# A change to a kernel

A Trainium2 kernel in raw Bass. Each change is traced through the code before it is run; then its result is given, and at the end why.

## The inputs

From the reference program:

~~~python
kernel_name = 'mk_adaln_d2_jaxref_r8_f7e1dc'
~~~

The reference program's inputs, by name, type and shape:

~~~text
L0_attn_hidden_states: float32 [2, 1024, 256]
L0_attn_in_proj_w: float32 [1024, 256]
L0_attn_conv_w: float32 [512, 4]
L0_attn_conv_b: float32 [512]
L0_attn_x_proj_w: float32 [48, 512]
L0_attn_dt_proj_w: float32 [512, 16]
L0_attn_dt_proj_b: float32 [512]
L0_attn_A_log: float32 [512, 16]
L0_attn_D: float32 [512]
L0_attn_out_proj_w: float32 [256, 512]
L0_ffn_router_w: float32 [8, 256]
L0_ffn_gate_w: float32 [8, 688, 256]
L0_ffn_up_w: float32 [8, 688, 256]
L0_ffn_down_w: float32 [8, 256, 688]
L0_c: float32 [2, 256]
L0_wmod: float32 [256, 1536]
L1_attn_Wq: float32 [3, 256, 256]
L1_attn_Wk: float32 [3, 256, 256]
L1_attn_Wv: float32 [3, 256, 256]
L1_attn_fc_w: float32 [256, 256]
L1_attn_fc_b: float32 [256]
L1_ffn_norm1_w: float32 [256]
L1_ffn_norm2_w: float32 [256]
L1_ffn_wq: float32 [256, 2048]
L1_ffn_wk: float32 [256, 512]
L1_ffn_wv: float32 [256, 512]
L1_ffn_wo: float32 [2048, 256]
L1_ffn_gate_w: float32 [256, 8]
L1_ffn_w1: float32 [8, 256, 512]
L1_ffn_w3: float32 [8, 256, 512]
L1_ffn_w2: float32 [8, 512, 256]
L1_c: float32 [2, 256]
L1_wmod: float32 [256, 1536]
~~~

## The kernel

This version passes the check below. Parts that the changes do not touch are left out, as marked.

~~~python
from contextlib import ExitStack, contextmanager
import numpy as np
import concourse.bass as bass
from concourse import mybir
P = 128
F32 = mybir.dt.float32
BF16 = mybir.dt.bfloat16
F32R = mybir.dt.float32r
I32 = mybir.dt.int32
U32 = mybir.dt.uint32
ALU = mybir.AluOpType
ACT = mybir.ActivationFunctionType
AX_X = mybir.AxisListType.X
B, L, D = 2, 1024, 256
NT = B * L // P
TB = L // P
KC = D // P
EPS = 1e-5
DI, NS, DTR, DC = 512, 16, 16, 4
CD = DI // P
EXP = 8
# ... lines 22 to 25 left out
SA, CA, GA, SB, CB, GB = range(6)
class Own:
    def __init__(self, eng, sem):
        self.eng, self.sem, self.base, self.n = eng, sem, 0, 0
    def mark(self, ins):
        ins.then_inc(self.sem, 1)
# ... lines 32 to 49 left out
def flat(ap):
    return ap.rearrange("p a b -> p (a b)")
# ... lines 52 to 79 left out
def over(ap, n):
    p, d = ap.shape
    return ap.rearrange("p (a d) -> p a d", a=1).to_broadcast([p, n, d])
def modvec(mod, b, which):
    return mod[:, ds(b), ds(which * D, D)].rearrange("p a d -> p (a d)")
def modulation(nc, g, layer, c_in, wmod, first=None):
    ctx = ExitStack()
    with ctx:
        sb = lambda n, s, d=F32: ctx.enter_context(nc.sbuf_tensor(f"m{layer}_{n}", s, d))
        sem = lambda n: ctx.enter_context(nc.semaphore(f"m{layer}_{n}"))
# ... lines 90 to 92 left out
        s_own = sem("own")
# ... lines 94 to 96 left out
        mod, ps = g.mod, g.ps
        block = ctx.enter_context(nc.Block())
        @block.sync
        def _(sp):
            with nc.allow_non_contiguous_dma(reason="256 values"):
# ... lines 102 to 114 left out
        def _(act):
            act.wait_ge(s_in, (layer + 1) * LOADED)
            act.activation(sc[:, :, :], cT[:, :, :], ACT.Silu).then_inc(s_silu, 1)
            act_sqrt(act, g.nrm, g, 1)
            for b in range(B):
                act.wait_ge(s_mm, layer * B + b + 1)
                act.activation(mod[:, b, :], ps[:, 4 * b:4 * b + 3, :].rearrange("p a n -> p (a n)"),
                               ACT.Copy).then_inc(s_raw, 1)
# ... lines 123 to 149 left out
def mamba(nc, g, w_in, conv_w, conv_b, xproj, dtw, dtb, a_log, dskip, w_out):
    ctx = ExitStack()
    with ctx:
        sb = lambda n, s, d=F32: ctx.enter_context(nc.sbuf_tensor(f"mb_{n}", s, d))
        x, mod, ps, ident, nrm = g.x, g.mod, g.ps, g.ident, g.nrm
        def sem(n):
            s = ctx.enter_context(nc.semaphore(f"mb_{n}"))
            g.spent.append(s)
            return s
        st, mean, var, sd, rstd, t_unused = nrm
        BK = B * CD
        NIT = BK * NS
        bb, dg = sb("bb", [P, NS, L]), sb("dg", [P, NS, L])
        ud = sb("ud", [P, 2, 2, L])
        xz, h, dbx, hts = sb("xz", [P, 2, L]), sb("h", [P, 2, L]), sb("dbx", [P, 2, L]), sb("hts", [P, 2, L])
        cw, cb, db, dsk = sb("cw", [P, CD, DC]), sb("cb", [P, CD]), sb("db", [P, CD]), sb("dsk", [P, CD])
        am = sb("am", [P, CD, NS])
        ct = sb("ct", [P, B, TB * NS])
        xn = bb[:, 0:2, :].rearrange("p a (t d) -> p (a t) d", d=D)
# ... lines 169 to 181 stand in the diff
        tmp = h[:, 0, 0:2 * D].rearrange("p (a d) -> p a d", a=2)
        dram = lambda n, s: nc.dram_tensor(f"mb_{n}", s, F32, kind="Internal").ap()
        d_u, d_dt, d_xa, d_z, d_g = (dram(n, [BK, P, L]) for n in ("du", "ddt", "dxa", "dz", "dgat"))
        d_b, d_dg = dram("db_rows", [B, NS, L]), dram("ddiag", [NS, P, L])
        s_in, s_win, s_own, s_am, s_pad = sem("in"), sem("win"), sem("own"), sem("am"), sem("pad")
        s_xn, s_tr, s_ip, s_ev = sem("xn"), sem("tr"), sem("ip"), sem("ev")
        s_tap, s_conv, s_xa, s_z = sem("tap"), sem("conv"), sem("xa"), sem("z")
# ... lines 189 to 196 stand in the diff
        s_skip, s_gated, s_gin, s_op, s_res = sem("skip"), sem("gated"), sem("gin"), sem("op"), sem("res")
# ... lines 198 to 203 stand in the diff
            loads = [(cw[:, :, :], conv_w.rearrange("(k p) n -> p k n", p=P)), (cb[:, :], conv_b), (db[:, :], dtb),
                     (dsk[:, :], dskip), (am[:, :, :], a_log.rearrange("(k p) n -> p k n", p=P)),
# ... lines 206 to 234 stand in the diff
                    sp.wait_ge(s_da, (kk - 1) * NS)
                sp.dma_start(ud[:, kk % 2, 0, :], d_u[kk]).then_inc(s_ud[kk % 2], 16)
                sp.dma_start(ud[:, kk % 2, 1, :], d_dt[kk]).then_inc(s_ud[kk % 2], 16)
            def load_xz(kk):
                if kk > 0:
                    sp.wait_ge(s_gated, kk)
                    sp.dma_start(d_g[kk - 1], xz[:, 0, :]).then_inc(s_gout, 16)
                    sp.wait_ge(s_gout, 16 * kk)
                sp.dma_start(xz[:, 0, :], d_xa[kk]).then_inc(s_xz, 16)
                sp.dma_start(xz[:, 1, :], d_z[kk]).then_inc(s_xz, 16)
            def load_rows(b, q):
                if b > 0:
                    sp.wait_ge(s_dbx, (b * CD - 1) * NS + 2 * q + 2)
                with nc.allow_non_contiguous_dma(reason="one row for all partitions"):
                    sp.dma_start(bb[:, 2 * q:2 * q + 2, :], d_b[b, 2 * q:2 * q + 2, :].rearrange(
                        "(a n) l -> a n l", a=1).to_broadcast([P, 2, L])).then_inc(s_bb[q], 16)
# ... lines 251 to 269 stand in the diff
                if kk == CD:
                    for q in range(NS // 2):
                        load_rows(1, q)
                        load_diag(1, q)
                load_xz(kk)
            last = (BK - 1) * NS
# ... lines 276 to 280 left out
            sp.wait_ge(s_gin, 16 * BK)
        @block.vector
        def _(dve):
            own = Own(dve, s_own)
            dve.memset(xp[:, :, 0:DC - 1], 0.0).then_inc(s_pad, 1)
            def normalised(b):
                if b > 0:
                    dve.wait_ge(s_tr, 4 * b)
                for j in range(TB):
                    c = b * TB + j
                    own.mark(dve.tensor_scalar(xn[:, j, :], x[:, c, :], mean[:, c:c + 1], rstd[:, c:c + 1],
                                               ALU.subtract, ALU.mult))
# ... lines 293 to 333 stand in the diff
                dve.scalar_tensor_tensor(xz[:, 0, :], xz[:, 0, :], dsk[:, kk % CD:kk % CD + 1], pair(3), ALU.mult,
                                         ALU.add).then_inc(s_skip, 1)
                dve.wait_ge(s_skip, kk + 1)
                dve.tensor_tensor(xz[:, 0, :], xz[:, 0, :], xz[:, 1, :], ALU.mult).then_inc(s_gated, 1)
            for at in range(NIT):
                kk, n = at // NS, at % NS
# ... lines 340 to 343 left out
                dve.tensor_tensor_scan(h[:, at % 2, :], pair(at % 2), dbx[:, at % 2, :], 0.0, ALU.mult, ALU.add).then_inc(s_h, 1)
                if n == 1 and kk > 0:
                    gate(kk - 1)
            gate(BK - 1)
# ... lines 348 to 355 left out
        def _(act):
            act.wait_ge(s_in, 16 * 7)
            act.activation(am[:, :, :], am[:, :, :], ACT.Exp).then_inc(s_am, 1)
            act.wait_ge(s_am, 1)
            act.activation(am[:, :, :], am[:, :, :], ACT.Copy, scale=-1.0).then_inc(s_am, 1)
            act.wait_ge(s_pad, 1)
# ... lines 362 to 420 stand in the diff
            def decay(at):
                kk, n = at // NS, at % NS
                if n == 0:
                    act.wait_ge(s_ud[kk % 2], 32 * (kk // 2 + 1))
                if at >= 2:
                    act.wait_ge(s_h, at - 1)
                act.activation(pair(at % 2), ud[:, kk % 2, 1, :], ACT.Exp, scale=am[:, kk % CD, n:n + 1]).then_inc(s_da, 1)
            decay(0)
            decay(1)
            for at in range(NIT):
                for half in range(2):
                    act.wait_ge(s_tp, 2 * at + half + 1)
                    if at >= 2:
                        act.wait_ge(s_y, at - 1)
                    act.activation(hts[:, at % 2, half * 512:(half + 1) * 512], ps[:, 4 + half, :], ACT.Copy).then_inc(s_ht, 1)
                if at + 2 < NIT:
# ... lines 437 to 461 stand in the diff
                    pool.wait_ge(s_ud[kk % 2], 32 * (kk // 2 + 1))
                if kk % CD == 0 and n % 2 == 0:
                    pool.wait_ge(s_bb[n // 2], 16 * (kk // CD + 1))
                if at >= 2:
                    pool.wait_ge(s_h, at - 1)
                pool.tensor_tensor(dbx[:, at % 2, :], ud[:, kk % 2, 0, :], bb[:, n, :], ALU.mult).then_inc(s_dbx, 1)
        @block.tensor
        def _(pe):
            def turned(b):
# ... lines 471 to 526 stand in the diff
                    if at >= 1:
                        pe.wait_ge(s_ht, 2 * (at - 1) + half + 1)
                    for q in range(4):
                        c = (4 * half + q) * P
                        tr = pe.transpose(ps[:, 4 + half, q * P:(q + 1) * P], h[:, at % 2, c:c + P], ident[:, :])
                    tr.then_inc(s_tp, 1)
            def sum_state(at):
                kk, n = at // NS, at % NS
                if n == 0 and kk > 0:
                    pe.wait_ge(s_skip, kk)
                if kk == 0 and n == 0:
                    pe.wait_ge(s_dg, NS)
                if kk == CD and n % 2 == 0:
                    pe.wait_ge(s_dgin[n // 2], 16)
                for half in range(2):
                    pe.wait_ge(s_ht, 2 * at + half + 1)
                    for q in range(4):
                        c = (4 * half + q) * P
                        mm = pe.matmul(ps[:, 6 + half, q * P:(q + 1) * P], hts[:, at % 2, c:c + P], dg[:, n, c:c + P],
                                       start=(n == 0 and q == 0), stop=(n == NS - 1), skip_group_check=True)
# ... lines 547 to 552 left out
            pe.wait_ge(s_gin, 16 * BK)
            pe.wait_ge(s_gated, BK)
# ... lines 555 to 578 left out
def spread(ap, n):
    p, d = ap.shape
    return ap.rearrange("p (d a) -> p d a", a=1).to_broadcast([p, d, n])
MOE_SEMS = ("in", "acc", "rows", "pad", "own", "nrm", "xn", "wt", "cols", "modT", "res", "tr", "xT", "lg", "lgT",
# ... lines 583 to 586 left out
def moe(nc, g, layer, F, router, gate_w, up_w, down_w, hs=None, norm_w=None, out=None):
    ctx = ExitStack()
    with ctx:
        sb = lambda n, s, d=F32: ctx.enter_context(nc.sbuf_tensor(f"e{layer}_{n}", s, d))
        sem = lambda n: g.moe_sems[n]
        x, mod, ps, ident = g.x, g.mod, g.ps, g.ident
# ... lines 593 to 595 left out
        NF = len(FCH)
        FULL = F // P
        HALF = NF // 2
        S = SLOT_TILES
        W = D + EXP
        RING = 4
        NG = NT // 4
        ROWS = B * L
# ... lines 604 to 617 left out
        xT, hT = c([2, KC * P]), c([2, NF * P])
# ... lines 619 to 650 left out
        s_own, s_nrm, s_xn, s_wt = sem("own"), sem("nrm"), sem("xn"), sem("wt")
        s_cols, s_modT, s_res = sem("cols"), sem("modT"), sem("res")
        s_tr, s_xT, s_lg, s_lgT, s_bt = sem("tr"), sem("xT"), sem("lg"), sem("lgT"), sem("bt")
# ... lines 654 to 698 left out
        def _(pool):
            if hs is not None:
                for b in range(B):
# ... lines 702 to 705 left out
                    ins = pool.tensor_tensor(x[:, v, :], x[:, v, :], res[:, v, :], ALU.add)
                ins.then_inc(s_res, 1)
# ... lines 708 to 726 left out
        def _(act):
            act_sqrt(act, nrm, g, 1)
            for r in range(NG):
# ... lines 730 to 734 left out
                for k in range(KC):
                    if hs is None:
                        q = (r // (NG // B)) * 2 * KC + k
                        ins = act.activation(xTg[:, r % 2, k, :], ps[:, 2 * (r % 2) + k, :], ACT.Identity,
                                             bias=modT[:, q + KC:q + KC + 1], scale=modT[:, q:q + 1])
                    else:
                        ins = act.activation(xTg[:, r % 2, k, :], ps[:, 2 * (r % 2) + k, :], ACT.Copy)
                ins.then_inc(s_xT, 1)
                if r >= 1:
# ... lines 744 to 746 left out
                    act.activation(lgT[:, (r - 1) % 2, :], ps[0:EXP, 4 + (r - 1) % 2, :], ACT.Copy).then_inc(s_lgT, 1)
            act.wait_ge(s_lg, NG)
            act.wait_ge(s_bt, NG - 2)
            act.activation(lgT[:, (NG - 1) % 2, :], ps[0:EXP, 4 + (NG - 1) % 2, :], ACT.Copy).then_inc(s_lgT, 1)
            act.wait_ge(s_exd, 1)
            act.activation(ex[:, :], ex[:, :], ACT.Exp).then_inc(s_ex, 1)
# ... lines 753 to 755 left out
            act.activation(v[:, 0, :, :], oht[:, :, :], ACT.Copy, scale=p1).then_inc(s_v0, 1)
            for i in range(S):
# ... lines 758 to 764 left out
                for a in range(2):
                    n = HALF if a == 0 else NF - HALF
                    ins = act.activation(hT[:, i % 2, a * HALF * P:(a * HALF + n) * P], ps[:, 4 + a, 0:n * P], ACT.Copy)
                ins.then_inc(s_hts, 1)
        @block.tensor
        def _(pe):
            if hs is None:
                for b in range(B):
                    for q, which in enumerate((CB, SB)):
                        for k in range(KC):
                            n = (b * 2 + q) * KC + k
                            tr = pe.transpose(ps[:, 6 + n // 4, (n % 4) * P:(n % 4 + 1) * P],
# ... lines 777 to 779 left out
            def turn(r):
# ... lines 781 to 783 left out
                for k in range(KC):
                    for t in range(4):
                        tr = pe.transpose(ps[:, 2 * (r % 2) + k, t * P:(t + 1) * P],
# ... lines 787 to 795 left out
            def back(r):
# ... lines 797 to 799 left out
                for t in range(4):
                    tr = pe.transpose(ps[:, 6, (4 * r + t) * EXP:(4 * r + t + 1) * EXP], lgT[:, r % 2, t * P:(t + 1) * P],
# ... lines 802 to 823 left out
            def turn_x(i):
# ... lines 825 to 827 left out
                for k in range(KC):
                    tr = pe.transpose(ps[:, 7, k * P:(k + 1) * P], xin[:, i % RING, k * P:(k + 1) * P], ident[:, :])
# ... lines 830 to 843 left out
            def turn_h(i):
# ... lines 845 to 847 left out
                for c, (f0, n) in enumerate(FCH):
                    a, col = (0, c) if c < HALF else (1, c - HALF)
                    tr = pe.transpose(ps[0:n, 4 + a, col * P:(col + 1) * P], hh[:, f0:f0 + n], ident[:, :])
# ... lines 851 to 872 left out
        def _(dve):
            own = Own(dve, s_own)
            st, mean, var, sd, rstd, t = nrm
            if hs is None:
                dve_rstd(dve, own, x, nrm, g, 1, False)
                for j in range(NT):
                    ins = dve.tensor_scalar(xn[:, j, 0:D], x[:, j, :], mean[:, j:j + 1], rstd[:, j:j + 1], ALU.subtract, ALU.mult)
# ... lines 880 to 885 left out
            else:
# ... lines 887 to 889 left out
                for j in range(NT):
                    ins = dve.scalar_tensor_tensor(xn[:, j, 0:D], hs[:, j, :], rstd[:, j:j + 1], nwb[:, :], ALU.mult, ALU.mult)
# ... lines 892 to 1007 left out
def attn1(nc, g, wq, wk, wv, fc_w, fc_b):
    ctx = ExitStack()
    with ctx:
        sb = lambda n, s, d=F32: ctx.enter_context(nc.sbuf_tensor(f"a1_{n}", s, d))
        sem = lambda n: ctx.enter_context(nc.semaphore(f"a1_{n}"))
        x, mod, ps, ident = g.x, g.mod, g.ps, g.ident
        SCALE = 1.0 / float(np.sqrt(np.float32(D)))
# ... lines 1015 to 1017 left out
        HI, LO = 0, 1
        THREE = ((HI, HI), (HI, LO), (LO, HI))
        hT = [sb("hT" + half, [P, KC, L], F32R) for half in ("hi", "lo")]
# ... lines 1021 to 1027 left out
        RING = LAG + 1
# ... lines 1029 to 1034 left out
        s_tr, s_hT, s_hl = sem("tr"), sem("hT"), sem("hl")
# ... lines 1036 to 1045 left out
        def pair(i):
            return flat(ps[:, 2 * i:2 * i + 2, :])
# ... lines 1048 to 1253 left out
def attn2(nc, g, hs, norm_w, wq, wk, wv, wo):
    ctx = ExitStack()
    with ctx:
        sb = lambda n, s, d=F32: ctx.enter_context(nc.sbuf_tensor(f"a2_{n}", s, d))
        sem = lambda n: ctx.enter_context(nc.semaphore(f"a2_{n}"))
        x, mod, ps, ident = g.x, g.mod, g.ps, g.ident
        SCALE = 1.0 / float(np.sqrt(HD))
# ... lines 1261 to 1268 left out
        HI, LO = 0, 1
        hT, wh, qT, kT, v, eT = ([
# ... lines 1271 to 1286 left out
        def pair(i, w=L, p=slice(0, P)):
            return flat(ps[p, 2 * i:2 * i + 2, :])[:, 0:w]
# ... lines 1289 to 1317 left out
        steps = sequence()
# ... lines 1319 to 1328 left out
        bank = {x: (4, 5, 7)[r % 3] for r, x in enumerate(ring)}
# ... lines 1330 to 1344 left out
        def _(dve):
# ... lines 1346 to 1360 left out
            with dve.Fori(0, B) as b, own.turn(b, B, KV * (REP * TB + TB)):
                for j in range(TB):
                    c = b * TB + j
                    ins = dve.scalar_tensor_tensor(xn[:, j, :], flat(hs[:, ds(c), :]), rstd[:, ds(c)], nwb[:, :], ALU.mult, ALU.mult)
# ... lines 1365 to 1383 left out
                def body(kv, follows):
# ... lines 1385 to 1403 left out
                    for what, i, h in steps:
# ... lines 1405 to 1430 left out
                        elif what == "out":
                            hj = flat(hs[:, ds(b * TB + i), :])
                            dve.wait_ge(s["wo"], it * TB + i + 1)
                            dve.tensor_tensor(hj, ps[:, bank[what, i, h], 0:D], hj, ALU.add).then_inc(s["hs"], 1)
# ... lines 1435 to 1468 left out
        def _(act):
            act.sem_inc(s["v"], 1)
            act_sqrt(act, nrm, g, 1)
            act_sqrt(act, nrm, g, 2)
            with act.Fori(0, B) as b:
                def high_weights(it, c):
                    at = (slice(None), slice(None), slice(c * WPIECE, (c + 1) * WPIECE))
                    act.wait_ge(s["w"], (it + 1) * 48)
                    act.activation(wh[HI][at], w_s[at], ACT.Copy).then_inc(s["whigh"], 1)
                for c in range(WPIECES):
                    high_weights(b * KV, c)
                for q in range(4):
                    act.wait_ge(s["tr"], b * 4 + q + 1)
                    act.activation(hT[HI][:, q // 2, (q % 2) * 512:(q % 2) * 512 + 512], ps[:, q, :], ACT.Copy).then_inc(s["hT"], 1)
                def high(it, i):
                    act.wait_ge(s["sum"], it * NPROJ + i + 1)
                    act.activation(qT[HI][:, i, :] if i < REP else kT[HI][:, :], r1[:, i % 2, :], ACT.Copy).then_inc(s["high"], 1)
                for i in range(NPROJ):
                    high(b * KV, i)
                def body(kv, follows):
                    it = b * KV + kv
                    act.wait_ge(s["unit"], it * UNITS + NPROJ + 1)
                    act.activation(flat(v[HI][:, :, :]), pair(NPROJ % 2), ACT.Copy).then_inc(s["v"], 1)
                    def exponentials(i, h):
# ... lines 1493 to 1497 left out
                        act.activation(e[:, i % 2, h, 0:(i + 1) * P], pair(n % 2, (i + 1) * P), ACT.Exp, bias=nb[:, q:q + 1],
                                       scale=SCALE, accum_out=sm[:, q:q + 1]).then_inc(s["e"], 1)
                    for what, i, h in act_steps:
# ... lines 1501 to 1506 left out
                        elif what == "turn":
                            k = i * (i + 1) // 2 + h
                            act.wait_ge(s["tp"], it * BLOCKS + k + 1)
                            act.activation(eT[HI][:, k % 3, :], ps[:, bank[what, i, h], :], ACT.Copy).then_inc(s["eT"], 1)
                        elif what == "value" and h == i:
# ... lines 1512 to 1514 left out
                            act.activation(ao[:, i % 2, :, :].rearrange("p a b -> p (a b)"), ps[:, 6, :], ACT.Copy).then_inc(s["ao"], 1)
                key_heads(act, b, body)
        @block.tensor
        def _(pe):
            pe.wait_ge(s["cst"], 1)
            with pe.Fori(0, B) as b:
                pe.wait_ge(s["xn"], b + 1)
                pe.wait_ge(s["hs"], 1 + b * KV * TB)
                for q in range(4):
                    for j in range(4):
                        tr = pe.transpose(ps[:, q, j * P:(j + 1) * P],
                                          xn[:, 4 * (q % 2) + j, (q // 2) * P:(q // 2 + 1) * P], ident[:, :])
                    tr.then_inc(s["tr"], 1)
# ... lines 1528 to 1540 left out
                def project_values(it):
                    pe.wait_ge(s["rot"], it * NPROJ + NPROJ - 1)
                    for j in range(TB):
                        for k in range(KC):
                            for x_, y_ in THREE:
                                mm = pe.matmul(ps[:, 2 * (NPROJ % 2) + j // 4, (j % 4) * P:(j % 4 + 1) * P],
                                               hT[x_][:, k, j * P:(j + 1) * P], wh[y_][:, k, NPROJ * HD:WC],
# ... lines 1548 to 1552 left out
                def body(kv, follows):
# ... lines 1554 to 1556 left out
                    def scores(i, h):
# ... lines 1558 to 1560 left out
                        elif i == 0 and h == 1:
# ... lines 1562 to 1584 left out
                    for what, i, j in steps:
                        if what == "score":
                            scores(i, j)
                        elif what in ("split", "weights"):
                            continue
                        elif what == "project":
                            if follows and i == NPROJ:
                                project_values(it + 1)
                            elif follows:
# ... lines 1594 to 1596 left out
                        elif what == "turn":
# ... lines 1598 to 1601 left out
                            for h in range(REP):
                                tr = pe.transpose(ps[:, bank[what, i, j], h * P:(h + 1) * P], e[:, i % 2, h, j * P:(j + 1) * P], ident[:, :])
                            tr.then_inc(s["tp"], 1)
                        elif what == "value":
# ... lines 1606 to 1614 left out
                        else:
                            pe.wait_ge(s["ao"], it * TB + i + 1)
                            ring_free(ring.index((what, i, j)))
                            for h in range(REP):
                                mm = pe.matmul(ps[:, bank[what, i, j], 0:D], ao[:, i % 2, h, :], flat(wo_s[:, ds(kv * REP + h), :]),
# ... lines 1620 to 1625 left out
def program(nc, d, out):
    g = Shared()
    ctx = ExitStack()
    with ctx:
        g.x = ctx.enter_context(nc.sbuf_tensor("x", [P, NT, D], F32))
        g.mod = ctx.enter_context(nc.sbuf_tensor("mod", [P, B, 6 * D], F32))
        g.ident = ctx.enter_context(nc.sbuf_tensor("ident", [P, P], F32))
        g.ps = ctx.enter_context(nc.psum_tensor("ps", [P, 8, 512], F32))
        g.s_var, g.s_sd = (ctx.enter_context(nc.semaphore(n)) for n in ("var", "sd"))
# ... lines 1635 to 1641 stand in the diff
        g.nrm = norm_buffers(lambda n, s: ctx.enter_context(nc.sbuf_tensor(n, s, F32)), "n")
        g.d = d
        def first(sp, s):
            sp.dma_start(g.x[:, :, :], d["hidden"].rearrange("(j p) d -> p j d", p=P)).then_inc(s, 16)
            sp.dma_start(g.ident[:, :], d["ident"]).then_inc(s, 16)
# ... lines 1647 to 1653 left out
        with hsctx:
            hs = hsctx.enter_context(nc.sbuf_tensor("hs", [P, NT, D], F32))
            attn2(nc, g, hs, d["n1"], d["wq"], d["wk"], d["wv"], d["wo"])
            moe(nc, g, 1, 512, d["router1"], d["g1"], d["u1"], d["d1"], hs, d["n2"], out)
def kernel(**inputs):
# ... lines 1659 to 1663 left out
    xp = a["L0_attn_x_proj_w"]
    pad16 = np.zeros((16, DI), np.float32)
    host = {
        "hidden": T(a["L0_attn_hidden_states"].reshape(B * L, D)),
        "ident": np.eye(P, dtype=np.float32),
        "c0": T(a["L0_c"]), "wmod0": T(a["L0_wmod"]), "c1": T(a["L1_c"]), "wmod1": T(a["L1_wmod"]),
        "w_in": T(a["L0_attn_in_proj_w"].T), "conv_w": T(a["L0_attn_conv_w"]), "conv_b": chunked(a["L0_attn_conv_b"]),
        "xproj": T(np.concatenate([xp[:DTR], pad16, xp[DTR + NS:], pad16, xp[DTR:DTR + NS]], 0).T), "dtw": T(a["L0_attn_dt_proj_w"].T),
# ... lines 1672 to 1679 left out
    ang = (k(L, dtype=np.float32)[:, None] * freq[None, :]).T
    host.update({
# ... lines 1682 to 1685 left out
        "moec": np.concatenate([
            (k(P)[:, None] < k(P)[None, :]).astype(np.float32), np.ones((P, P), np.float32),
            wide(k(P) % NT > 0), wide(k(P)), wide(k(SLOT_TILES)), wide(EXP - k(EXP)), wide(row16), wide(k(NT)),
            (k(P) + 1).astype(np.float32).reshape(P, 1), (B * L + 1 + k(P)).astype(np.float32).reshape(P, 1)], 1),
# ... lines 1690 to 1701 left out
    out = nc.dram_tensor("out_x", (B * L, D), F32, kind="ExternalOutput").ap()
    program(nc, d, out)
    r = _run(nc, [{f"in_{k}": v for k, v in host.items()}], core_ids=[0])
    return r.results[0]["out_x"].reshape(B, L, D)
~~~

## The check

Each version is built for the chip and then run in the instruction-level simulator with its race detector on. The run must end, and the outputs must be finite and agree with the reference within bounds. A version can fail by a data race, a semaphore race, a deadlock, NaN or inf, wrong values, a read of memory that it has not written, or a refusal by the build. The simulator fills memory that was never written with NaN and refuses most reads of bytes that still belong to an earlier tile. The race detector takes semaphore waits and drains, with what follows from them, as order. Queue order serves between TensorE's matmuls and transposes, except in the row-tile case below; on another engine it does not order a compute instruction's write after an earlier compute instruction's read, whatever the distance. It also counts as data races, when nothing orders them, two engines on one PSUM bank and 32-partition quadrant, reads included; two matmuls from different row tiles of one tiling mode into one bank and quadrant; and two Pool instructions in which different Q7 cores both read or both write the same 16 partitions, the cores being counted from each operand's start partition. A wait on an engine's compute instruction covers its earlier compute instructions. Most reads of SBUF or PSUM bytes last written under another tensor's name are refused, padding included.

## Change 1, to the kernel above

~~~diff
--- before.py
+++ after.py
@@ -169,13 +169,14 @@
         hT = [bb[:, 2:4, :], bb[:, 4:6, :]]
         win = bb[:, 6:8, :]
         xa = [bb[:, 8:12, :], bb[:, 12:16, :]]
-        dtv, abs_v = bb[:, 0:4, :], bb[:, 4:8, :]
+        dtv, abs_v = [bb[:, 0:4, :], bb[:, 4:8, :]], [dg[:, 12:16, :], bb[:, 8:12, :]]
+        zeros = dg[:, NS - 1, :]
         words = ud[:, :, :, :].rearrange("p a b l -> p (a b l)")
         XPW = L + DC - 1
         xp = words[:, 0:2 * XPW].rearrange("p (a l) -> p a l", a=2)
         wx = words[:, 2 * L + 64:2 * L + 64 + CD * 80].rearrange("p (k n) -> p k n", k=CD)
         wdt = words[0:DTR, 3 * L:3 * L + DI]
-        xc, zr, ur, dgr = h[:, :, :], xz[:, :, :], dbx[:, :, :], h[:, :, :]
+        xc, zr, ur = h[:, :, :], xz[:, :, :], dbx[:, :, :]
         xd = [hts[0:80, 0, :], hts[0:80, 1, :]]
         gt = [[bb[:, k, :] for k in range(CD)], [bb[:, 4 + k, :] for k in range(CD - 1)] + [xz[:, 0, :]]]
         wout = bb[:, 7, :].rearrange("p (k n) -> p k n", k=CD)
@@ -189,8 +190,8 @@
         s_dbl, s_xd, s_ctp, s_ct, s_dg = sem("dbl"), sem("xd"), sem("ctp"), sem("ct"), sem("dg")
         s_dt, s_abs, s_exp, s_log, s_sp, s_u = sem("dt"), sem("abs"), sem("exp"), sem("log"), sem("sp"), sem("u")
         s_zout, s_uout = [sem("zout0"), sem("zout1")], [sem("uout0"), sem("uout1")]
-        s_xaout, s_dtout, s_bout = sem("xaout"), [sem("dtout0"), sem("dtout1")], sem("bout")
-        s_dgout = g.dgout_sems
+        s_xaout, s_dtout, s_bout = [sem("xaout0"), sem("xaout1")], [sem("dtout0"), sem("dtout1")], sem("bout")
+        s_zero, s_zfill, s_dgout, s_relu = sem("zero"), sem("zfill"), sem("dgout"), sem("relu")
         s_ud, s_xz, s_gout = [sem("ud0"), sem("ud1")], sem("xz"), sem("gout")
         s_bb, s_dgin = [sem(f"bb{q}") for q in range(NS // 2)], [sem(f"dgin{q}") for q in range(NS // 2)]
         s_da, s_dbx, s_h, s_tp, s_ht, s_y = sem("da"), sem("dbx"), sem("h"), sem("tp"), sem("ht"), sem("y")
@@ -198,6 +199,8 @@
         block = ctx.enter_context(nc.Block())
         def pair(i):
             return flat(ps[:, 2 * i:2 * i + 2, :])
+        def dt_pair(b, k):
+            return 2 if b == 1 and k % 2 else 3
         @block.sync
         def _(sp):
             sp.dma_start(win, w_in.rearrange("(k p) n -> p k n", p=P)).then_inc(s_win, 16)
@@ -206,29 +209,41 @@
                      (wx, xproj.rearrange("(k p) n -> p k n", p=P)), (wdt, dtw)]
             for dst, src in loads:
                 sp.dma_start(dst, src).then_inc(s_in, 16)
+            sp.wait_ge(s_zero, 1)
+            sp.dma_start(d_dg.rearrange("n p l -> p n l"), over(zeros, NS)).then_inc(s_zfill, 16)
             def spill_z(b, k):
                 sp.wait_ge(s_z, 2 * (b * CD + k) + 2)
                 sp.dma_start(d_z[b * CD + k], zr[:, k % 2, :]).then_inc(s_zout[k % 2], 16)
             def spill_xa(b, k):
                 sp.wait_ge(s_xa, b * CD + k + 1)
-                sp.dma_start(d_xa[b * CD + k], xa[b][:, k, :]).then_inc(s_xaout, 16)
-            for k in range(CD):
-                spill_z(0, k)
+                sp.dma_start(d_xa[b * CD + k], xa[b][:, k, :]).then_inc(s_xaout[b], 16)
+            def spill_rows(b):
+                sp.wait_ge(s_xd, b + 1)
+                sp.dma_start(d_b[b], xd[b][64:80, :]).then_inc(s_bout, 16)
+            def spill_steps(b, k):
+                sp.wait_ge(s_sp, b * CD + k + 1)
+                sp.dma_start(d_dt[b * CD + k], dtv[b][:, k, :]).then_inc(s_dtout[b], 16)
+                sp.wait_ge(s_u, b * CD + k + 1)
+                sp.dma_start(d_u[b * CD + k], ur[:, k % 2, :]).then_inc(s_uout[k % 2], 16)
             for k in range(CD):
                 spill_xa(0, k)
             for k in range(CD):
-                spill_z(1, k)
+                spill_z(0, k)
+            spill_rows(0)
             for k in range(CD):
                 spill_xa(1, k)
-            for b in range(B):
-                sp.wait_ge(s_xd, b + 1)
-                sp.dma_start(d_b[b], xd[b][64:80, :]).then_inc(s_bout, 16)
-            for b in range(B):
-                for k in range(CD):
-                    sp.wait_ge(s_sp, b * CD + k + 1)
-                    sp.dma_start(d_dt[b * CD + k], dtv[:, k, :]).then_inc(s_dtout[b], 16)
-                    sp.wait_ge(s_u, b * CD + k + 1)
-                    sp.dma_start(d_u[b * CD + k], ur[:, k % 2, :]).then_inc(s_uout[k % 2], 16)
+            spill_z(1, 0)
+            for k in range(CD):
+                spill_steps(0, k)
+            for k in range(1, CD):
+                spill_z(1, k)
+            spill_rows(1)
+            flat_dg = d_dg.rearrange("n p l -> n (p l)")
+            sp.wait_ge(s_zfill, 16)
+            with nc.allow_non_contiguous_dma(reason="only the diagonals"):
+                for q in range(TB):
+                    sp.dma_start(flat_dg[:, q * P:q * P + (P - 1) * (L + 1) + 1:L + 1],
+                                 xd[1][32:48, q * P:(q + 1) * P]).then_inc(s_dgout, 16)
             def load_ud(kk):
                 if kk >= 2:
                     sp.wait_ge(s_dbx, (kk - 1) * NS)
@@ -251,19 +266,28 @@
             def load_diag(b, q):
                 sp.wait_ge(s_y, (b * CD - 1) * NS + 2 * q + 2)
                 sp.dma_start(dg[:, 2 * q:2 * q + 2, :], d_dg[2 * q:2 * q + 2].rearrange("n p l -> p n l")).then_inc(s_dgin[q], 16)
+            sp.wait_ge(s_dtout[0], 16 * CD)
             for q in range(2):
-                sp.wait_ge(s_dtout[q], 16 * CD)
+                sp.wait_ge(s_uout[q], 16 * CD // 2)
+            load_ud(0)
+            sp.wait_ge(s_bout, 16 * B)
+            load_rows(0, 0)
+            load_rows(0, 1)
+            for k in range(CD):
+                spill_steps(1, k)
+            for b in range(B):
+                sp.wait_ge(s_xaout[b], 16 * CD)
+            for q in (4, 5, 6, 7):
+                load_rows(0, q)
+            sp.wait_ge(s_dtout[1], 16 * CD)
+            for q in (2, 3):
+                load_rows(0, q)
+            for q in range(2):
                 sp.wait_ge(s_uout[q], 16 * CD)
                 sp.wait_ge(s_zout[q], 16 * CD)
-            sp.wait_ge(s_xaout, 16 * BK)
-            sp.wait_ge(s_bout, 16 * B)
-            load_ud(0)
-            for q in range(NS // 2):
-                load_rows(0, q)
             load_ud(1)
             load_xz(0)
-            for q in range(2):
-                sp.wait_ge(s_dgout[q], 16 * NS // 2)
+            sp.wait_ge(s_dgout, 16 * TB)
             for kk in range(1, BK):
                 if kk + 1 < BK:
                     load_ud(kk + 1)
@@ -293,41 +317,58 @@
                 own.wait()
                 own(dve.tensor_tensor(xn, xn, over(mod[:, b, CA * D:(CA + 1) * D], TB), ALU.mult))
                 dve.tensor_tensor(xn, xn, over(mod[:, b, SA * D:(SA + 1) * D], TB), ALU.add).then_inc(s_xn, 1)
-            def conv(b):
-                for k in range(CD):
-                    dve.wait_ge(s_tap, b * CD + k + 1)
-                    for tap in range(DC - 1):
-                        ins = dve.scalar_tensor_tensor(xc[:, k % 2, :], xp[:, k % 2, tap:tap + L], cw[:, k, tap:tap + 1],
-                                                       xc[:, k % 2, :], ALU.mult, ALU.add)
-                        if tap < DC - 2:
-                            own(ins)
-                        else:
-                            ins.then_inc(s_conv, 1)
+            def conv(b, k):
+                dve.wait_ge(s_tap, b * CD + k + 1)
+                for tap in range(DC - 1):
+                    ins = dve.scalar_tensor_tensor(xc[:, k % 2, :], xp[:, k % 2, tap:tap + L], cw[:, k, tap:tap + 1],
+                                                   xc[:, k % 2, :], ALU.mult, ALU.add)
+                    if tap < DC - 2:
+                        own(ins)
+                    else:
+                        ins.then_inc(s_conv, 1)
             def split_xd(b):
                 dve.wait_ge(s_dbl, b + 1)
-                dve.tensor_copy(xd[b], flat(ps[0:80, 2 * b:2 * b + 2, :])).then_inc(s_xd, 1)
+                dve.tensor_copy(xd[b], flat(ps[0:80, 4:6, :])).then_inc(s_xd, 1)
             def columns(b):
                 dve.wait_ge(s_ctp, b + 1)
-                dve.tensor_copy(ct[:, b, :], ps[:, 2 * b, 0:TB * NS]).then_inc(s_ct, 1)
-            def steps(b):
-                for k in range(CD):
-                    i = b * CD + k
-                    dve.wait_ge(s_log, i + 1)
-                    own(dve.tensor_tensor(dtv[:, k, :], dtv[:, k, :], abs_v[:, k, :], ALU.add))
-                    dve.sem_inc(s_sp, 1)
-                    if i >= 2:
-                        dve.wait_ge(s_uout[k % 2], 16 * (i // 2))
-                    dve.tensor_tensor(ur[:, k % 2, :], dtv[:, k, :], xa[b][:, k, :], ALU.mult).then_inc(s_u, 1)
+                dve.tensor_copy(ct[:, b, :], ps[:, 4, 0:TB * NS]).then_inc(s_ct, 1)
+            def relu(b, k):
+                dve.wait_ge(s_dt, b * CD + k + 1)
+                if b == 0 and k == 0:
+                    dve.wait_ge(s_ip, 16)
+                dve.tensor_scalar(dtv[b][:, k, :], pair(dt_pair(b, k)), db[:, k:k + 1], 0.0, ALU.add, ALU.max).then_inc(s_relu, 1)
+            def steps(b, k):
+                i = b * CD + k
+                dve.wait_ge(s_log, i + 1)
+                dve.wait_ge(s_relu, i + 1)
+                own(dve.tensor_tensor(dtv[b][:, k, :], dtv[b][:, k, :], abs_v[b][:, k, :], ALU.add))
+                dve.sem_inc(s_sp, 1)
+                if i >= 2:
+                    dve.wait_ge(s_uout[k % 2], 16 * (i // 2))
+                dve.tensor_tensor(ur[:, k % 2, :], dtv[b][:, k, :], xa[b][:, k, :], ALU.mult).then_inc(s_u, 1)
             normalised(0)
             normalised(1)
-            conv(0)
-            conv(1)
+            for k in range(CD):
+                conv(0, k)
             split_xd(0)
+            conv(1, 0)
+            columns(0)
+            for k in range(CD - 1):
+                relu(0, k)
+                conv(1, k + 1)
+            relu(0, CD - 1)
             split_xd(1)
-            columns(0)
-            steps(0)
+            steps(0, 0)
+            steps(0, 1)
             columns(1)
-            steps(1)
+            relu(1, 0)
+            steps(0, 2)
+            relu(1, 1)
+            steps(0, 3)
+            relu(1, 2)
+            relu(1, 3)
+            for k in range(CD):
+                steps(1, k)
             def gate(kk):
                 dve.wait_ge(s_y, (kk + 1) * NS)
                 dve.wait_ge(s_xz, 32 * (kk + 1))
@@ -362,59 +403,73 @@
             def rows_of(b):
                 for q in range(4):
                     act.wait_ge(s_tr, 4 * b + q + 1)
-                    act.activation(hT[b][:, q // 2, (q % 2) * 512:(q % 2) * 512 + 512], ps[:, (b * 20 + q) % 8, :],
+                    act.activation(hT[b][:, q // 2, (q % 2) * 512:(q % 2) * 512 + 512], ps[:, (b * 20 + q) % 4, :],
                                    ACT.Copy).then_inc(s_ev, 1)
             def activated(b, k):
                 act.wait_ge(s_conv, b * CD + k + 1)
                 act.activation(xa[b][:, k, :], xc[:, k % 2, :], ACT.Silu).then_inc(s_xa, 1)
-            def projected(b):
-                for e in range(16):
-                    bank = (b * 20 + 4 + e) % 8
-                    act.wait_ge(s_ip, b * 16 + e + 1)
-                    c, t = e // 2, e % 2
-                    if c < CD:
-                        if t == 0 and b * CD + c >= 2:
-                            act.wait_ge(s_conv, b * CD + c - 1)
-                        act.activation(xp[:, c % 2, DC - 1 + t * 512:DC - 1 + (t + 1) * 512], ps[:, bank, :], ACT.Copy).then_inc(s_ev, 1)
-                        if t == 1:
-                            if b * CD + c >= 2:
-                                act.wait_ge(s_xa, b * CD + c - 1)
-                            act.wait_ge(s_ev, b * 20 + 4 + e + 1)
-                            act.activation(xc[:, c % 2, :], xp[:, c % 2, DC - 1:], ACT.Identity, bias=cb[:, c:c + 1],
-                                           scale=cw[:, c, DC - 1:DC]).then_inc(s_tap, 1)
-                            if c >= 1:
-                                activated(b, c - 1)
-                    else:
-                        k = c - CD
-                        if e == 2 * CD:
-                            activated(b, CD - 1)
-                        if t == 0 and b * CD + k >= 2:
-                            act.wait_ge(s_zout[k % 2], 16 * ((b * CD + k) // 2))
-                        act.activation(zr[:, k % 2, t * 512:(t + 1) * 512], ps[:, bank, :], ACT.Silu).then_inc(s_ev, 1)
-                        act.wait_ge(s_ev, b * 20 + 4 + e + 1)
-                        act.sem_inc(s_z, 1)
-            rows_of(0)
-            projected(0)
-            rows_of(1)
-            projected(1)
-            act.wait_ge(s_xd, B)
-            for b in range(B):
-                if b > 0:
-                    act.wait_ge(s_dtout[b - 1], 16 * CD)
-                for k in range(CD):
-                    act.wait_ge(s_dt, b * CD + k + 1)
-                    if b > 0:
-                        act.wait_ge(s_u, (b - 1) * CD + k + 1)
-                    act.activation(dtv[:, k, :], pair(2 + k % 2), ACT.Relu, bias=db[:, k:k + 1])
-                    if b > 0:
-                        act.wait_ge(s_sp, (b - 1) * CD + k + 1)
-                    act.activation(abs_v[:, k, :], pair(2 + k % 2), ACT.Abs, bias=db[:, k:k + 1]).then_inc(s_abs, 1)
+            def inner(b, c):
+                i = b * CD + c
+                if i >= 2:
+                    act.wait_ge(s_conv, i - 1)
+                for t in range(2):
+                    ticket = b * 20 + 4 + 2 * c + t
+                    act.wait_ge(s_ip, b * 16 + 2 * c + t + 1)
+                    act.activation(xp[:, c % 2, DC - 1 + t * 512:DC - 1 + (t + 1) * 512], ps[:, ticket % 4, :],
+                                   ACT.Copy).then_inc(s_ev, 1)
+                if i >= 2:
+                    act.wait_ge(s_xa, i - 1)
+                act.wait_ge(s_ev, ticket + 1)
+                act.activation(xc[:, c % 2, :], xp[:, c % 2, DC - 1:], ACT.Identity, bias=cb[:, c:c + 1],
+                               scale=cw[:, c, DC - 1:DC]).then_inc(s_tap, 1)
+            def gates(b, k):
+                i = b * CD + k
+                if i >= 2:
+                    act.wait_ge(s_zout[k % 2], 16 * (i // 2))
+                for t in range(2):
+                    ticket = b * 20 + 12 + 2 * k + t
+                    act.wait_ge(s_ip, b * 16 + 8 + 2 * k + t + 1)
+                    act.activation(zr[:, k % 2, t * 512:(t + 1) * 512], ps[:, ticket % 4, :], ACT.Silu).then_inc(s_ev, 1)
+                act.wait_ge(s_ev, ticket + 1)
+                act.sem_inc(s_z, 2)
+            def absolute(b, k):
+                act.wait_ge(s_relu, b * CD + k + 1)
+                if b == 0 and k == 0:
+                    act.wait_ge(s_zfill, 16)
+                if b == 1 and k == 0:
+                    act.wait_ge(s_u, CD)
+                    act.wait_ge(s_xaout[0], 16 * CD)
+                act.activation(abs_v[b][:, k, :], pair(dt_pair(b, k)), ACT.Abs, bias=db[:, k:k + 1]).then_inc(s_abs, 1)
+            def log1p(b):
                 for k in range(CD):
                     act.wait_ge(s_abs, b * CD + k + 1)
-                    act.activation(abs_v[:, k, :], abs_v[:, k, :], ACT.Exp, scale=-1.0).then_inc(s_exp, 1)
+                    act.activation(abs_v[b][:, k, :], abs_v[b][:, k, :], ACT.Exp, scale=-1.0).then_inc(s_exp, 1)
                 for k in range(CD):
                     act.wait_ge(s_exp, b * CD + k + 1)
-                    act.activation(abs_v[:, k, :], abs_v[:, k, :], ACT.Ln, bias=1.0).then_inc(s_log, 1)
+                    act.activation(abs_v[b][:, k, :], abs_v[b][:, k, :], ACT.Ln, bias=1.0).then_inc(s_log, 1)
+            rows_of(0)
+            for k in range(CD):
+                inner(0, k)
+                if k > 0:
+                    activated(0, k - 1)
+            activated(0, CD - 1)
+            for k in range(CD):
+                gates(0, k)
+            rows_of(1)
+            inner(1, 0)
+            for k in range(1, CD):
+                inner(1, k)
+                activated(1, k - 1)
+                absolute(0, k - 1)
+            activated(1, CD - 1)
+            gates(1, 0)
+            absolute(0, CD - 1)
+            log1p(0)
+            for k in range(1, CD):
+                gates(1, k)
+            for k in range(CD):
+                absolute(1, k)
+            log1p(1)
             act.wait_ge(s_am, 2)
             act.wait_ge(s_ctp, B)
             act.wait_ge(s_ct, B)
@@ -437,25 +492,15 @@
                     decay(at + 2)
         @block.gpsimd
         def _(pool):
-            def diagonals(b, n, dst):
-                for q in range(TB):
-                    ins = pool.tensor_scalar(dst[:, q * P:(q + 1) * P], ident[:, :], ct[:, b, q * NS + n:q * NS + n + 1], 1.0,
-                                             ALU.mult, ALU.mult)
-                ins.then_inc(s_dg, 1)
+            pool.memset(zeros, 0.0).then_inc(s_zero, 1)
             pool.wait_ge(s_ct, 1)
             for n in range(NS):
-                diagonals(0, n, dg[:, n, :])
-            pool.wait_ge(s_ct, 2)
-            pool.wait_ge(s_xa, BK)
-            for n in range(NS):
-                if n >= 2:
-                    pool.wait_ge(s_dgout[n % 2], 16 * (n // 2))
-                diagonals(1, n, dgr[:, n % 2, :])
-                pool.wait_ge(s_dg, NS + n + 1)
-                pool.dma_start(d_dg[n], dgr[:, n % 2, :]).then_inc(s_dgout[n % 2], 16)
+                if n == 12:
+                    pool.wait_ge(s_sp, CD)
+                pool.tensor_tensor(dg[:, n, :].rearrange("p (q c) -> p q c", q=TB), over(ident[:, :], TB),
+                                   spread(ct[:, 0, n::NS], P), ALU.mult).then_inc(s_dg, 1)
             for q in range(2):
                 pool.wait_ge(s_uout[q], 16 * CD)
-                pool.wait_ge(s_dgout[q], 16 * NS // 2)
             for at in range(NIT):
                 kk, n = at // NS, at % NS
                 if n == 0:
@@ -471,56 +516,69 @@
                 pe.wait_ge(s_xn, b + 1)
                 for q in range(4):
                     ticket = b * 20 + q
-                    if ticket >= 8:
-                        pe.wait_ge(s_ev, ticket - 7)
+                    if ticket >= 4:
+                        pe.wait_ge(s_ev, ticket - 3)
                     for j in range(4):
-                        tr = pe.transpose(ps[:, ticket % 8, j * P:(j + 1) * P],
+                        tr = pe.transpose(ps[:, ticket % 4, j * P:(j + 1) * P],
                                           xn[:, 4 * (q % 2) + j, (q // 2) * P:(q // 2 + 1) * P], ident[:, :])
                     tr.then_inc(s_tr, 1)
-            def projected(b):
-                pe.wait_ge(s_win, 16)
-                pe.wait_ge(s_ev, b * 20 + 4)
-                for e in range(16):
+            def projected(b, e0, e1):
+                if e0 == 0:
+                    pe.wait_ge(s_win, 16)
+                    pe.wait_ge(s_ev, b * 20 + 4)
+                for e in range(e0, e1):
                     ticket = b * 20 + 4 + e
-                    if ticket >= 8:
-                        pe.wait_ge(s_ev, ticket - 7)
+                    pe.wait_ge(s_ev, ticket - 3)
                     c, t = e // 2, e % 2
                     for k in range(KC):
-                        mm = pe.matmul(ps[:, ticket % 8, :], win[:, k, c * P:(c + 1) * P], hT[b][:, k, t * 512:(t + 1) * 512],
+                        mm = pe.matmul(ps[:, ticket % 4, :], win[:, k, c * P:(c + 1) * P], hT[b][:, k, t * 512:(t + 1) * 512],
                                        start=(k == 0), stop=(k == KC - 1))
                     mm.then_inc(s_ip, 1)
             def narrow(b):
+                if b > 0:
+                    pe.wait_ge(s_ct, b)
                 for k in range(CD):
                     pe.wait_ge(s_xa, b * CD + k + 1)
                     for t in range(2):
-                        mm = pe.matmul(ps[0:80, 2 * b + t, :], wx[:, k, :], xa[b][:, k, t * 512:(t + 1) * 512],
+                        mm = pe.matmul(ps[0:80, 4 + t, :], wx[:, k, :], xa[b][:, k, t * 512:(t + 1) * 512],
                                        start=(k == 0), stop=(k == CD - 1))
                 mm.then_inc(s_dbl, 1)
             def columns(b):
                 pe.wait_ge(s_xd, b + 1)
                 for q in range(TB):
-                    tr = pe.transpose(ps[:, 2 * b, q * NS:(q + 1) * NS], xd[b][32:48, q * P:(q + 1) * P], ident[32:48, 32:48])
+                    tr = pe.transpose(ps[:, 4, q * NS:(q + 1) * NS], xd[b][32:48, q * P:(q + 1) * P], ident[32:48, 32:48])
                 tr.then_inc(s_ctp, 1)
-            def steps(b):
-                for k in range(CD):
-                    if b * CD + k >= 2:
-                        pe.wait_ge(s_abs, b * CD + k - 1)
-                    for t in range(2):
-                        mm = pe.matmul(ps[:, 4 + 2 * (k % 2) + t, :], wdt[:, k * P:(k + 1) * P],
-                                       xd[b][0:DTR, t * 512:(t + 1) * 512], start=True, stop=True)
-                    mm.then_inc(s_dt, 1)
+            def steps(b, k):
+                if b == 1 and k == 1:
+                    pe.wait_ge(s_ct, 2)
+                elif b * CD + k >= 1:
+                    pe.wait_ge(s_abs, b * CD + k - (b == 1 and k >= 2))
+                for t in range(2):
+                    mm = pe.matmul(ps[:, 2 * dt_pair(b, k) + t, :], wdt[:, k * P:(k + 1) * P],
+                                   xd[b][0:DTR, t * 512:(t + 1) * 512], start=True, stop=True)
+                mm.then_inc(s_dt, 1)
             turned(0)
-            projected(0)
+            projected(0, 0, 16)
             turned(1)
-            projected(1)
+            projected(1, 0, 2)
             pe.wait_ge(s_in, 16 * 7)
-            pe.wait_ge(s_ev, 40)
-            for b in range(B):
-                narrow(b)
-            for b in range(B):
-                columns(b)
-                steps(b)
+            narrow(0)
+            projected(1, 2, 4)
+            columns(0)
+            steps(0, 0)
+            for k in range(1, CD):
+                projected(1, 2 * k + 2, 2 * k + 4)
+                steps(0, k)
+            projected(1, 10, 12)
+            narrow(1)
+            projected(1, 12, 14)
+            columns(1)
+            projected(1, 14, 16)
+            for k in range(CD):
+                steps(1, k)
             pe.wait_ge(s_abs, BK)
+            pe.wait_ge(s_relu, BK)
+            pe.wait_ge(s_ct, B)
             def turn_state(at):
                 pe.wait_ge(s_h, at + 1)
                 for half in range(2):
@@ -1635,7 +1693,6 @@
         g.s_io = ctx.enter_context(nc.semaphore("io"))
         g.mod_sems = [ctx.enter_context(nc.semaphore(f"mod_{n}")) for n in ("in", "silu", "mm", "raw")]
         g.moe_sems = {n: ctx.enter_context(nc.semaphore(f"moe_{n}")) for n in MOE_SEMS}
-        g.dgout_sems = [ctx.enter_context(nc.semaphore(f"mb_dgout{q}")) for q in range(2)]
         g.pool_sems = [[ctx.enter_context(nc.semaphore(f"e{l}_{n}")) for n in ("xin0", "xin1", "xin2", "xin3", "add")] for l in range(2)]
         g.spent = list(g.moe_sems.values())
         g.norms = 0
~~~

### Trace

1. The diff in order.
 - Aliases: `dtv` and `abs_v` become per-batch (bb[0:4], bb[4:8]; dg[12:16], bb[8:12]). `zeros = dg[:, 15, :]`; `dgr` goes.
 - Semaphores: `s_xaout` becomes a pair, `s_dgout` a single one; `s_zero`, `s_zfill`, `s_relu` are new; `g.dgout_sems` goes.
 - SP: zero fill of `d_dg`, reordered spills, eight diagonal DMAs out of `xd[1][32:48]`, and row loads spread among spills.
 - DVE: `conv`, `relu`, `steps` per chunk; relu moves here from ACT.
 - ACT: `inner`, `gates`, `absolute`, `log1p`; the ring shrinks to banks 0-3.
 - Pool: a memset, one `tensor_tensor` per n, no DMA of diagonals.
 - PE: a 4-bank ring, `narrow` in banks 4-5, step pairs from `dt_pair`.

2. Zero fill. Pool's memset of dg[15] gives `s_zero`, SP waits for it, and `over(zeros, NS)` is [128,16,1024], matching "n p l -> p n l". ACT writes dg[12+k] only after `act.wait_ge(s_zfill, 16)` at k=0, so dg[15] is not overwritten under the read. Pool's n=12..15 wait for `s_sp` 4, after which `abs_v[0]` is dead. Closed.

3. Diagonal addresses. Element p of the slice is q*128 + p*1025 = p*1024 + (q*128+p), the diagonal of row p. `xd[1][32:48, q*128:(q+1)*128]` is [16,128] and rows 32:48 are C by the layout of `xproj`. `sp.wait_ge(s_zfill, 16)` comes first. `load_diag` reads `d_dg` after `sp.wait_ge(s_dgout, 128)`, and 8 DMAs give 128. The destination is closed.

4. Pool products. `ct[:, 0, n::NS]` has 8 columns, `spread` makes it [128,8,128], and `over(ident,8)` has the same shape; both are in SBUF. The value ident[p,c]*ct[p,q*16+n] matches the old loop. Closed.

5. PSUM ring. Ticket t uses bank t%4 and waits for `s_ev` t-3, that is, eviction of ticket t-4. ACT evicts 0-3, 4-11, 12-19, 20-23, 24-31, 32-39 in ticket order. At ticket 26 the wait is 23; at 39 it is 36, reached by `gates(1,1)`. Closed.

6. Banks 4-7. `columns(0)` waits for `s_xd` 1, `narrow(1)` for `s_ct` 1, `columns(1)` for `s_xd` 2, and `steps(1,1)` on banks 4-5 for `s_ct` 2. On banks 6-7, `steps(0,k)` and `steps(1,0)` wait for `s_abs` equal to the earlier count; `steps(1,2)` waits for 5 and `steps(1,3)` for 6. `absolute` waits for `s_relu`, so the DVE and ACT reads of a pair are ordered. Closed.

7. Is there a cycle? ACT's `inner(1,1)` needs `s_ip` 20, from `projected(1,2,4)` after `narrow(0)`, which needs only `s_xa` 4. `gates(1,3)` needs `s_zout[1]` 48, from `spill_z(1,1)`, behind `spill_steps(0,3)`, behind DVE `steps(0,3)`. That comes after `relu(1,1)`, which needs PE `steps(1,1)`, behind `projected(1,14,16)` and `s_ev` 36 from `gates(1,1)`. `gates(1,1)` needs only 32 of `s_zout[1]`. The chain ends. `steps(1,2)` on PE waits for `absolute(1,0)`, later than `gates(1,3)`, and DVE meets `relu(1,2)` only after `steps(0,3)`. No cycle.

8. SBUF aliases in bb and ud. `relu(0,0)` writes bb[0] after `s_ip` 16 and `s_dt` 1; by then `turned(1)` has read xn and `projected(0)` has read hT[0]. `relu(1,*)` writes bb[4:8] after all of PE's projections, since PE `steps(1,0)` follows them. `absolute(1,0)` writes over xa[0] after `s_u` 4 and `s_xaout[0]` 64. `load_rows(0,0..1)` follows `s_dtout[0]` 64 and `s_uout` 32 each. Rows 4-7 follow `s_u` 8 and both `s_xaout`; rows 2-3 follow `s_dtout[1]`. `load_ud(0)` covers words 0-2047 over xp, and SP has passed `s_u` 4, later on DVE than `conv(1,3)`. `load_ud(1)` covers wx and wdt and follows all `s_uout`. Closed.

9. The new read of hts. `xd[1]` is `hts[0:80, 1, :]`, now read by the eight DMAs with `.then_inc(s_dgout, 16)`. Who next writes hts[:,1,:]? ACT at at=1: `act.activation(hts[:, at % 2, half * 512:...], ps[:, 4 + half, :], ACT.Copy)`, over all 128 partitions, rows 32:48 included. Its waits are `s_tp` 3 and 4; the `s_y` wait applies only from at=2.

10. Is that write behind `s_dgout`? Backwards: `s_tp` 3 needs `s_h` 2; the scan consumes dbx[1], and Pool makes that after `s_ud[0]` 32, `s_bb[0]` 16 and `s_uout` 64 each. `s_bb[0]` comes from `load_rows(0,0)`, issued after `sp.wait_ge(s_bout, 32)`, so the `d_b` spills are covered. The diagonal DMAs are not: they were issued earlier on SP, but SP's only wait on them is `sp.wait_ge(s_dgout, 16 * TB)`, after `load_ud(1)` and `load_xz(0)`. Everything at=1 needs has been issued before that wait: `load_ud(0)`, `load_rows(0,0)`, `spill_steps(1,k)`.

11. Could another edge order it? ACT's waits just before `decay(0)` are `s_am` 2, `s_ctp` 2 and `s_ct` 2, which cover PE's transposes out of `xd[1]`, not the DMA. Pool's old waits on `s_dgout` were removed with `diagonals`. DVE has lines left out before the scan, but they are unchanged, and `s_dgout` was a list before and is one semaphore now, so the same line could hardly use it in both. Does the SP queue's order serve? The Trainium skill's DMA page says that DMA completion is not FIFO per issuing engine and that a later DMA's semaphore says nothing certain about an earlier one's engines; only the full completion count is an order. So the completion of `load_rows` or of the `d_u` spills does not prove that the diagonal DMAs have finished reading. These consist of 4-byte elements, 2048 per DMA.

12. The other slot: hts[:,0,:] at at=0 covers `xd[0]`, whose DMA reader is only `d_b[0]`, waited through `s_bout`. PE's readings end before `s_abs` 8. xz: `load_xz(0)` follows `s_zout` 64 each. dbx: Pool waits for `s_uout` 64. These close, so only hts slot 1 stays open.

13. Weighing. Values, shapes, banks and the wait graph come out consistent. The one open fault is a write after read: ACT's copy into `hts[:, 1, :]` at at=1 against the DMAs that read `xd[1][32:48]`, with `s_dgout` awaited only later and only by SP. In time the DMAs may well be finished, so values would likely be right, but a detector that counts only semaphore order should report the pair. The doubt is whether the detector gives DMAs of one queue some order. The forecast is a data race.

Verdict before the run: it fails with a data race (chance of passing: 25 in 100).

### Result

The version passed the check. It also gave the right result on a Trainium2 chip.

## Why change 1 passed

A near version failed with a data race:

~~~text
PsumBankConflict: PSUM bank conflict (core 0): DVE READ(ps) and the earlier Activation READ(ps) both use PSUM bank 6, partitions 0-31, and nothing orders them: the earlier instruction is Activation instruction #46 and engine DVE is only synchronized with Activation instructions through #41.
Prior Instruction I-1263 : ACT Activation wait:S[mb_zfill]>=16 out=[dt.float32@mb_dg_set+12288:[[16384, 128], [1, 1024]]] in=[dt.float32@ps_set+3072:[[4096, 128], [1, 1024]], dt.float32@mb_db_set:[[4, 128], [1, 1]], 1, 0] func=ActivationFunctionType.Abs  update:S[mb_abs]++1
[cut]
~~~

From that version to this one:

~~~diff
--- before.py
+++ after.py
@@ -200,4 +200,6 @@
         def pair(i):
             return flat(ps[:, 2 * i:2 * i + 2, :])
+        def dt_pair(b, k):
+            return 2 if b == 1 and k % 2 else 3
         @block.sync
         def _(sp):
@@ -335,5 +337,5 @@
                 if b == 0 and k == 0:
                     dve.wait_ge(s_ip, 16)
-                dve.tensor_scalar(dtv[b][:, k, :], pair(3), db[:, k:k + 1], 0.0, ALU.add, ALU.max).then_inc(s_relu, 1)
+                dve.tensor_scalar(dtv[b][:, k, :], pair(dt_pair(b, k)), db[:, k:k + 1], 0.0, ALU.add, ALU.max).then_inc(s_relu, 1)
             def steps(b, k):
                 i = b * CD + k
@@ -432,5 +434,5 @@
                 act.sem_inc(s_z, 2)
             def absolute(b, k):
-                act.wait_ge(s_dt, b * CD + k + 1)
+                act.wait_ge(s_relu, b * CD + k + 1)
                 if b == 0 and k == 0:
                     act.wait_ge(s_zfill, 16)
@@ -438,5 +440,5 @@
                     act.wait_ge(s_u, CD)
                     act.wait_ge(s_xaout[0], 16 * CD)
-                act.activation(abs_v[b][:, k, :], pair(3), ACT.Abs, bias=db[:, k:k + 1]).then_inc(s_abs, 1)
+                act.activation(abs_v[b][:, k, :], pair(dt_pair(b, k)), ACT.Abs, bias=db[:, k:k + 1]).then_inc(s_abs, 1)
             def log1p(b):
                 for k in range(CD):
@@ -548,9 +550,10 @@
                 tr.then_inc(s_ctp, 1)
             def steps(b, k):
-                if b * CD + k >= 1:
-                    pe.wait_ge(s_abs, b * CD + k)
-                    pe.wait_ge(s_relu, b * CD + k)
+                if b == 1 and k == 1:
+                    pe.wait_ge(s_ct, 2)
+                elif b * CD + k >= 1:
+                    pe.wait_ge(s_abs, b * CD + k - (b == 1 and k >= 2))
                 for t in range(2):
-                    mm = pe.matmul(ps[:, 6 + t, :], wdt[:, k * P:(k + 1) * P],
+                    mm = pe.matmul(ps[:, 2 * dt_pair(b, k) + t, :], wdt[:, k * P:(k + 1) * P],
                                    xd[b][0:DTR, t * 512:(t + 1) * 512], start=True, stop=True)
                 mm.then_inc(s_dt, 1)
~~~

The easiest place to break was PSUM pair 3: `relu` on DVE and `absolute` on ACT now both read the matmul's result there. The message and the Trainium skill's PSUM page give one rule: two engines reading one bank and quadrant must be ordered. In the near version `absolute` waited for `s_dt`, the same event that releases `relu`. The message names bank 6 and the earlier ACT `Abs` with the `mb_zfill` wait, that is `absolute(0, 0)`. The DVE read is likely `relu(0, 0)`. Here `act.wait_ge(s_relu, b * CD + k + 1)` puts ACT after DVE.

The access the trace feared, ACT's write to `hts[:, 1, :]`, also has an order. The diagonal DMAs only read `xd[1]`, and SP then issues `load_rows(0, 0)`. By the DMA page's rule on k, both use 16 engines. That page says a later descriptor's completion on one engine and queue guarantees that earlier ones have finished reading. Pool waits for `s_bb[0]` at 16, then `s_dbx`, `s_h` and `s_tp` lead to ACT. That the detector counts this order is likely; no message shows it.

The trace in hindsight. Step 11 went wrong. It took "completion is not FIFO per issuing engine" as covering a finished read, and wrote that completion of `load_rows` "does not prove that the diagonal DMAs have finished reading". The page's warning there concerns a later DMA on fewer engines, and its ordering section separates reading, which is guaranteed, from writing, which is not.

The printed shapes decide it: `xd[1][32:48, ...]` has 16 rows, and `load_rows(0, 0)` has 128 partitions on both sides, so all 16 engines serve both on the SP queue. Step 10 had found the chain through `s_bb[0]` and dropped it. Step 13 fell with it, although it named the right doubt. Step 6 closed the bank conflict correctly, though it lists `steps(1,3)` under banks 6-7 where `dt_pair` puts it on banks 4-5; the remaining counts hold.

To carry over. When a DMA's source buffer is reused without a wait on that DMA, check whether a later DMA on the same queue and all the same engines is awaited: by the DMA page that covers the earlier reads. When a second engine begins to read a PSUM bank, make one reader wait for the other, not only for the matmul.
